# A change to a kernel

A Trainium2 kernel in raw Bass. Each change is traced through the code before it is run; then its result is given, and at the end why.

## The inputs

From the reference program:

~~~python
kernel_name = 'mk_lm_tower_d1_tok_ids1024_r4_e086c0'
~~~

The reference program's inputs, by name, type and shape:

~~~text
x: int32 [4, 2048]
L0_tok_emb_0: float32 [5000, 256]
L0_tok_proj_0: float32 [256, 256]
L0_tok_emb_1: float32 [5000, 64]
L0_tok_proj_1: float32 [256, 64]
L0_tok_emb_2: float32 [15000, 16]
L0_tok_proj_2: float32 [256, 16]
L0_tok_emb_3: float32 [7000, 4]
L0_tok_proj_3: float32 [256, 4]
L0_attn_Wq: float32 [256, 256]
L0_attn_Wk: float32 [256, 256]
L0_attn_Wv: float32 [256, 256]
L0_attn_Wo: float32 [256, 256]
L0_attn_fmq_w: float32 [32, 32]
L0_attn_fmq_b: float32 [32]
L0_attn_fmk_w: float32 [32, 32]
L0_attn_fmk_b: float32 [32]
L0_attn_rms_w: float32 [32]
L0_ffn_router_prob: float32 [4, 512, 4]
L0_ffn_norm_w: float32 [256]
L0_ffn_norm_b: float32 [256]
L0_ffn_q_w: float32 [256, 256]
L0_ffn_q_b: float32 [256]
L0_ffn_k_w: float32 [256, 256]
L0_ffn_k_b: float32 [256]
L0_ffn_v_w: float32 [256, 256]
L0_ffn_v_b: float32 [256]
L0_ffn_o_w: float32 [256, 256]
L0_ffn_o_b: float32 [256]
~~~

## The kernel

This version passes the check below. Parts that the changes do not touch are left out, as marked.

~~~python
import concourse.bass as bass
from concourse import mybir
from contextlib import ExitStack
import numpy as np
F32 = mybir.dt.float32
F32R = mybir.dt.float32r
I32 = mybir.dt.int32
ALU = mybir.AluOpType
ACT = mybir.ActivationFunctionType
AX = mybir.AxisListType
P = 128
B, T, D, H, E = 4, 2048, 256, 8, 4
DH = D // H
KD = D // P
NB = T // E
TB = NB // P
CUT = [0, 5000, 10000, 25000, 32000]
# ... lines 18 to 22 left out
PAIRS = H // 2
NK = [2, 1, 1, 1]
MK = [[128, 128], [128], [64], [32]]
class Chain:
    def __init__(self, eng, sem):
        self.eng, self.sem, self.k = eng, sem, 0
    def link(self, ins):
        self.k += 1
        ins.then_inc(self.sem, 1)
        self.eng.wait_ge(self.sem, self.k)
def rsqrt(dve, chain, out, v, half):
    chain.link(dve.tensor_scalar(out.bitcast(I32), v.bitcast(I32), -0.5, float(0x5F3759DF),
                                 ALU.mult, ALU.add))
    for step in range(3):
        chain.link(dve.tensor_tensor(half, v, out, ALU.mult))
        chain.link(dve.scalar_tensor_tensor(half, half, -0.5, out, ALU.mult, ALU.mult))
        chain.link(dve.scalar_tensor_tensor(out, half, 1.5, out, ALU.add, ALU.mult))
def split_product(pe, out, left, right, first, last):
# ... lines 41 to 47 stand in the diff
            return ctx.enter_context(nc.sbuf_tensor(name, shape, dt))
        sems = {}
        def sem(name):
            if name not in sems:
                sems[name] = ctx.enter_context(nc.semaphore("s1_" + name))
            return sems[name]
        bank = [ctx.enter_context(nc.psum_tensor(f"tb{i}", [P, 512], F32)) for i in range(8)]
        ident = sb("ident", [P, P])
        mask = sb("mask", [P, 4, P])
        bq_feat = sb("bq_feat", [P, 1])
        bk_feat = sb("bk_feat", [P, 1])
# ... lines 59 to 64 stand in the diff
        member = sb("member", [P, 4, B * T // P])
        s_proj = [sb(f"s_proj{i}", [P, 3, D], F32R) for i in range(2)]
# ... lines 67 to 74 left out
        def index_block(dve, f, par):
            dve.tensor_copy(idx_blk[:, par, :, :], index[:, :, 4 * f:4 * f + 4]).then_inc(sem("indexed"), 1)
# ... lines 77 to 83 left out
        with ExitStack() as setup:
            def tmp(name, shape, dt=F32):
                return setup.enter_context(nc.sbuf_tensor(name, shape, dt))
# ... lines 87 to 97 left out
            wo_s = tmp("wo_s", [P, KD, D])
# ... lines 99 to 105 stand in the diff
                loaded_splits.append(([x[:, 0:2, :] for x in s_proj], proj_t[:, 0:2, :]))
                loaded_splits.append(([x[0:TAIL, 2, :] for x in s_proj], proj_t[0:TAIL, 2, :]))
                loaded_splits.append(([x[:, :, :] for x in s_wo], wo_s[:, :, :]))
                combined_splits = [([x[:, k, :] for x in dst], bank[2 * k + i][:, :])
                                   for k in range(KD) for i, dst in enumerate((s_wq, s_wk))]
                rows = lambda w: w.rearrange("(k p) n -> p k n", p=P)
                column = lambda v: v.rearrange("(p a) -> p a", a=1)
                @block.sync
                def _(sp):
                    sp.dma_start(tokens[:, :], a["tokens"]).then_inc(sem("tokens_loaded"), 16)
                    loads = [(wq_rows[:, :, :], rows(a["Wq"])), (wk_rows[:, :, :], rows(a["Wk"])),
                             (wv_t[:, :, :], rows(a["Wv_t"])), (fq_t[:, :, :], rows(a["q_w_t"])),
                             (fk_t[:, :, :], rows(a["k_w_t"])), (fv_t[:, :, :], rows(a["v_w_t"])),
# ... lines 119 to 125 stand in the diff
                    for dst, src in loads:
                        sp.dma_start(dst, src).then_inc(sem("loaded"), 16)
                @block.gpsimd
                def _(pool):
                    pool.memset(ident[:, :], 0.0).then_inc(sem("const"), 1)
                    pool.memset(mask[:, :, :], 1.0).then_inc(sem("const"), 1)
                    pool.wait_ge(sem("const"), 2)
                    pool.affine_select(out=ident[:, :], in_=ident[:, :], compare_op=ALU.not_equal, fill=1.0,
                                       base=0, pattern=[[-1, P]], channel_multiplier=1).then_inc(sem("const"), 1)
                    pool.affine_select(out=mask[:, :, :], in_=mask[:, :, :], compare_op=ALU.is_ge, fill=0.0,
                                       base=0, pattern=[[0, 4], [1, P]], channel_multiplier=-1)\
                        .then_inc(sem("const"), 1)
                    pool.wait_ge(sem("indexed"), 1)
                    gather(pool, 0)
                @block.scalar
                def _(act):
# ... lines 142 to 146 left out
                    for j in range(4):
                        rows32 = slice(DH * j, DH * j + DH)
                        for dst, src in ((rms_col, "rms_w"), (bq_feat, "fmq_b"), (bk_feat, "fmk_b")):
                            act.dma_start(dst[rows32, :], column(a[src])).then_inc(sem("by_head_loaded"), 16)
# ... lines 151 to 196 left out
                def _(pe):
                    pe.wait_ge(sem("negated"), 2)
                    pe.wait_ge(sem("loaded"), LOADS * 16)
                    for k in range(KD):
                        for j in range(KD):
                            pe.matmul(bank[2 * k][:, j * 256:j * 256 + 256], wq_rows[:, j, k * P:k * P + P],
                                      fm_q[:, :, :, :].rearrange("p a b c -> p (a b c)"), start=True, stop=True)
                            last = pe.matmul(bank[2 * k + 1][:, j * 256:j * 256 + 256],
                                             wk_rows[:, j, k * P:k * P + P],
                                             fm_k[:, :, :, :].rearrange("p a b c -> p (a b c)"),
                                             start=True, stop=True)
                        last.then_inc(sem("feat_w"), 1)
# ... lines 209 to 232 left out
        h1 = sb("h1", [P, TB, D])
        resid = sb("resid", [P, TB, D])
# ... lines 235 to 237 left out
        hi = sb("hi", [P, 4, NB], F32R)
        lo = sb("lo", [P, 4, NB], F32R)
        v2 = sb("v2", [P, TB, D])
        BLOCKS = B * E
# ... lines 242 to 247 stand in the diff
            old, new, far = n - 1 >= 0, n + 1 < BLOCKS, n + 2 < BLOCKS
# ... lines 249 to 284 left out
        def filled(*use):
            return sem(f"bank{turning[use] % 3}_filled"), turning[use] // 3 + 1
        def emptied(*use):
            return sem(f"bank{turning[use] % 3}_emptied"), turning[use] // 3 + 1
        with nc.Block() as block:
            @block.gpsimd
            def _(pool):
# ... lines 292 to 302 stand in the diff
                    gather(pool, f % 2)
# ... lines 304 to 311 left out
            @block.sync
            def _(sp):
                for n in range(BLOCKS):
# ... lines 315 to 321 stand in the diff
                        sp.dma_start(scr["hi"][row, :, cols], hi[:, j, :].bitcast(F32)).then_inc(sem("hi_stored"), 16)
                        sp.wait_ge(*emptied("qk", n, j))
                        sp.dma_start(scr["lo"][row, :, cols], lo[:, j, :].bitcast(F32)).then_inc(sem("lo_stored"), 16)
                    for half in range(2):
                        sp.wait_ge(*emptied("v2", n, half))
# ... lines 327 to 333 stand in the diff
            @block.tensor
            def _(pe):
                def claim(*use):
                    i = turning[use]
                    if i >= 3:
                        pe.wait_ge(sem(f"bank{i % 3}_emptied"), i // 3)
                    return bank[i % 3]
                def fill(mm, *use):
                    mm.then_inc(filled(*use)[0], 1)
# ... lines 343 to 484 left out
                def values(n):
                    e = n % E
                    for half in range(2):
                        out = claim("v2", n, half)
                        for tile in (2 * half, 2 * half + 1):
                            for k, m in enumerate(MK[e]):
                                mm = split_product(pe, out[:, (tile % 2) * D:(tile % 2) * D + D],
                                                   [x[0:m, k, tile * P:tile * P + P] for x in xn_t],
                                                   [x[0:m, k, :] for x in s_fv], k == 0, k == NK[e] - 1)
                        fill(mm, "v2", n, half)
# ... lines 495 to 703 left out
            def _(dve):
# ... lines 705 to 794 left out
                        dve.wait_ge(sem("resid_ready"), n)
# ... lines 796 to 818 left out
                def values(n):
                    if n:
                        dve.wait_ge(sem("v2_stored"), 32 * n)
                    for half in range(2):
                        dve.wait_ge(*filled("v2", n, half))
                        dve.tensor_tensor(v2[:, 2 * half:2 * half + 2, :],
                                          bank_of("v2", n, half)[:, :].rearrange("p (a b) -> p a b", a=2),
                                          fv_b[:, :].unsqueeze(1).broadcast_to([P, 2, D]), ALU.add)\
                            .then_inc(emptied("v2", n, half)[0], 1)
# ... lines 828 to 886 left out
                first_stats()
# ... lines 888 to 925 stand in the diff
        return [(ahead, i % NMAX + a) for a in range(QB)] if ahead < TASKS else []
    seq, seq_last = [], []
    for kt in range(KT):
# ... lines 929 to 934 left out
    NU = len(seq)
# ... lines 936 to 938 left out
    ctx = ExitStack()
    with ctx:
        def sb(name, shape, dt=F32):
            return ctx.enter_context(nc.sbuf_tensor(name, shape, dt))
        sems = {}
        def sem(name):
            if name not in sems:
                sems[name] = ctx.enter_context(nc.semaphore("s2_" + name))
            return sems[name]
        bank = [ctx.enter_context(nc.psum_tensor(f"ab{i}", [P, 512], F32)) for i in range(8)]
        max_bank, score_bank, out_bank, sum_bank = bank[0:3], bank[3:6], bank[6], bank[7]
        qs = [sb(f"qs{i}", [P, T], F32R) for i in range(3)]
        ks = [sb(f"ks{i}", [P, T], F32R) for i in range(SLOTS)]
        vs = [sb(f"vs{i}", [P, KT, DH]) for i in range(SLOTS)]
        probs = sb("probs", [P, RING, T])
        prob_sum = sb("prob_sum", [P, 2, T])
        ones = sb("ones", [P, DH])
        ident2 = sb("ident2", [P, P])
        part_max = sb("part_max", [P, 2, KT, QB])
        max_parts = sb("max_parts", [P, QB, 2])
# ... lines 959 to 981 stand in the diff
                def load_queries(g):
                    if g >= 3:
                        sp.wait_ge(sem("pv_done"), KT * (g - 2))
                    for j, (b, h, e) in enumerate(tasks[g]):
                        row, cols = 4 * b + 2 * (h // 4), slice(DH * (h % 4), DH * (h % 4) + DH)
                        for n, part in enumerate(("hi", "hi", "lo")):
# ... lines 988 to 1009 stand in the diff
                    sp.dma_start(qs[g % 3][ROWS:NEG, r * 512:r * 512 + 512].bitcast(F32),
                                 neg_rows[:, r, :].bitcast(F32))\
# ... lines 1012 to 1050 stand in the diff
                        p = max(p for p in range(NMAX) if p % 3 == i)
# ... lines 1052 to 1065 stand in the diff
                    mm.then_inc(sem("sum_done"), 1)
                def sem_base(g):
                    return QB + NU * g
                def values(g, kt):
# ... lines 1070 to 1092 stand in the diff
                        i = order.index(unit)
                        if i >= 3:
# ... lines 1095 to 1098 left out
                    for kt in range(KT):
                        made = max_units(g, kt)
                        for j in range(QB):
                            if kt == 0 and j == 0:
                                if g == 0:
                                    pe.wait_ge(sem("unit_emptied"), QB)
                                pe.wait_ge(sem("rows_loaded"), 48 * (g + 1))
# ... lines 1106 to 1112 stand in the diff
                            if i < len(order) and order[i][0] == "maxima":
                                maxima(g + 1, order[i][1], through(order[i]))
                            if made:
# ... lines 1116 to 1128 stand in the diff
                        r = i // KT - 1
# ... lines 1130 to 1140 stand in the diff
                    act.wait_ge(sem("unit_done"), count)
                    act.copy(neg_rows[:, r, :], src[0:8, 0:P]).then_inc(sem("unit_emptied"), 1)
                def copy_out(g):
                    act.wait_ge(sem("pv_done"), KT * (g + 1))
# ... lines 1145 to 1151 stand in the diff
                        if unit == ("scores", 1, 0) and g:
                            copy_out(g - 1)
                        if unit == ("scores", INVERT_AT + 1, 2) and g:
                            spread(g - 1)
                        count = QB + NU * g + i + 1
                        if unit[0] == "maxima":
                            maxima_rows(score_bank[i % 3], unit[1], count)
# ... lines 1159 to 1175 stand in the diff
                    turn(g)
                copy_out(TASKS - 1)
                spread(TASKS - 1)
            @block.gpsimd
            def _(pool):
# ... lines 1181 to 1202 stand in the diff
            @block.vector
            def _(dve):
                def reduce_unit(g, i):
                    qt, j = i // QB, i % QB
# ... lines 1207 to 1210 left out
                    if i % KT == KT - 1:
                        dve.wait_ge(sem("max_reduced"), NMAX * g + i + 1)
                        part = part_max[:, r % 2, QB * r:QB * r + QB, :]
                        whole, rounded = max_parts[:, :, 0], max_parts[:, :, 1].bitcast(F32R)
                        dve.tensor_reduce(neg[:, r % 2, 0, :].bitcast(F32R), part, AX.X, ALU.max, negate=True)
                        dve.tensor_reduce(whole, part, AX.X, ALU.max, negate=True).then_inc(sem("row_max"), 1)
                        dve.tensor_reduce(rounded, part, AX.X, ALU.max).then_inc(sem("row_max"), 1)
                        dve.wait_ge(sem("row_max"), 2 * (QB * g + r) + 2)
                        dve.tensor_reduce(neg[:, r % 2, 1, :], max_parts[:, :, :], AX.X, ALU.add)\
# ... lines 1220 to 1236 stand in the diff
                            back(g - 1)
                    if g:
                        dve.wait_ge(sem("out_ready"), g)
                for i in range(NMAX + QB * LEAD):
                    reduce_unit(i // NMAX, i % NMAX)
                for g in range(TASKS):
# ... lines 1243 to 1349 stand in the diff
    scr = {
        "hi": scratch("scr_hi", (B * 2 * 2, P, T)),
# ... lines 1352 to 1364 stand in the diff
    "proj_0_t": "L0_tok_proj_0", "proj_1_t": "L0_tok_proj_1", "proj_2_t": "L0_tok_proj_2",
# ... lines 1366 to 1392 left out
~~~

## The check

Each version is built for the chip and then run in the instruction-level simulator with its race detector on. The run must end, and the outputs must be finite and agree with the reference within bounds. A version can fail by a data race, a semaphore race, a deadlock, NaN or inf, wrong values, a read of memory that it has not written, or a refusal by the build. The simulator fills memory that was never written with NaN and refuses most reads of bytes that still belong to an earlier tile.

## Change 1, to the kernel above

~~~diff
--- before.py
+++ after.py
@@ -41,7 +41,7 @@
     pe.matmul(out, left[0], right[0], start=first, stop=False)
     pe.matmul(out, left[0], right[1], start=False, stop=False)
     return pe.matmul(out, left[1], right[0], start=False, stop=last)
-def token_stage(nc, a, scr):
+def token_stage(nc, a, scr, out):
     ctx = ExitStack()
     with ctx:
         def sb(name, shape, dt=F32):
@@ -59,6 +59,7 @@
         fq_b = sb("fq_b", [P, KD])
         fk_b = sb("fk_b", [P, KD])
         fv_b = sb("fv_b", [P, D])
+        fo_b = sb("fo_b", [P, D])
         nw = sb("nw", [P, KD])
         nb = sb("nb", [P, KD])
         index = sb("index", [P, 4, B * T // P], I32)
@@ -99,7 +100,7 @@
             fq_t = tmp("fq_t", [P, KD, D])
             fk_t = tmp("fk_t", [P, KD, D])
             fv_t = tmp("fv_t", [P, KD, D])
-            LOADS = 20
+            LOADS = 21
             with nc.Block() as block:
                 loaded_splits = [([x[:, :, :] for x in dst], src[:, :, :]) for dst, src in (
                     (s_wv, wv_t), (s_fq, fq_t), (s_fk, fk_t), (s_fv, fv_t))]
@@ -119,7 +120,8 @@
                              (wo_t[:, :, :], rows(a["Wo_t"])),
                              (proj_t[:, 0:2, :], rows(a["proj_0_t"])), (proj_t[0:64, 2, :], a["proj_1_t"]),
                              (proj_t[64:80, 2, :], a["proj_2_t"]), (proj_t[80:84, 2, :], a["proj_3_t"]),
-                             (fv_b[:, :], a["v_b"].rearrange("(a n) -> a n", a=1).broadcast_to([P, D]))]
+                             (fv_b[:, :], a["v_b"].rearrange("(a n) -> a n", a=1).broadcast_to([P, D])),
+                             (fo_b[:, :], a["o_b"].rearrange("(a n) -> a n", a=1).broadcast_to([P, D]))]
                     for dst, src in [(fq_b, "q_b"), (fk_b, "k_b"), (nw, "norm_w"), (nb, "norm_b")]:
                         loads += [(dst[:, k:k + 1], column(a[src][k * P:(k + 1) * P])) for k in range(KD)]
                     assert len(loads) == LOADS
@@ -242,6 +244,9 @@
         QK = [[0, 1, 2, 3] if e == 0 else [0, 2, 3] for e in range(E)]
         def qk_before(n):
             return sum(len(QK[i % E]) for i in range(n))
+        def resid_before(n):
+            return sum(1 if i % E == 0 else 2 for i in range(n))
+        rows_out = out.rearrange("b (e t p) d -> b e p t d", e=E, p=P)
         def tiles_before(n):
             return sum(NK[i % E] for i in range(n))
         def bank_order(n):
@@ -292,11 +297,16 @@
                 def residual(n):
                     pool.wait_ge(sem("x2_stats"), n + 1)
                     if n:
-                        pool.wait_ge(sem("resid_stored"), 16 * n)
+                        pool.wait_ge(sem("resid_stored"), 16 * resid_before(n))
                     for tile in range(TB):
                         ins = pool.tensor_scalar(resid[:, tile, :], h1[:, tile, :], res_scale[:, tile:tile + 1],
                                                  shift_2[:, 0, tile:tile + 1], ALU.mult, ALU.add)
-                    ins.then_inc(sem("resid_ready"), 1)
+                    ins.then_inc(sem("resid_made"), 1)
+                    pool.wait_ge(sem("resid_made"), n + 1)
+                    m = D >> n % E
+                    pool.tensor_tensor(resid[:, :, 0:m], resid[:, :, 0:m],
+                                       fo_b[:, 0:m].unsqueeze(1).broadcast_to([P, TB, m]), ALU.add)\
+                        .then_inc(sem("resid_ready"), 1)
                 def next_gather(f):
                     pool.wait_ge(sem("indexed"), f + 1)
                     pool.wait_ge(*filled("emb_t", f - 2, 2))
@@ -315,7 +325,10 @@
                     b, e = n // E, n % E
                     cols = slice(e * NB, e * NB + NB)
                     sp.wait_ge(sem("resid_ready"), n + 1)
-                    sp.dma_start(scr["resid"][n, :, :, :], resid[:, :, :]).then_inc(sem("resid_stored"), 16)
+                    m = D >> e
+                    sp.dma_start(scr["resid"][n, :, :, 0:m], resid[:, :, 0:m]).then_inc(sem("resid_stored"), 16)
+                    if e:
+                        sp.dma_start(rows_out[b, e, :, :, m:D], resid[:, :, m:D]).then_inc(sem("resid_stored"), 16)
                     for i, j in enumerate(QK[e]):
                         row = 4 * b + 2 * (j % 2) + j // 2
                         sp.wait_ge(sem("hi_ready"), qk_before(n) + i + 1)
@@ -327,7 +340,7 @@
                     for k in range(KD):
                         sp.dma_start(scr["v"][8 * b + 4 * k + e, :, :, :], v2[:, :, k * P:k * P + P])\
                             .then_inc(sem("v2_stored"), 16)
-                sp.wait_ge(sem("resid_stored"), 16 * BLOCKS)
+                sp.wait_ge(sem("resid_stored"), 16 * resid_before(BLOCKS))
                 sp.wait_ge(sem("hi_stored"), 16 * qk_before(BLOCKS))
                 sp.wait_ge(sem("lo_stored"), 16 * qk_before(BLOCKS))
                 sp.wait_ge(sem("v2_stored"), 32 * BLOCKS)
@@ -888,38 +901,72 @@
                 first_normed(1)
                 for n in range(BLOCKS + 1):
                     turn(n)
-def attention_stage(nc, a, scr, prefetch):
+def attention_stage(nc, a, scr, out):
     KT = T // P
     QB = T // 512
     SCALE = float(D) ** -0.5
     RING = 8
-    BY_PE = [9, 11, 12, 14, 15]
-    BY_POOL = [k for k in range(KT) if k not in BY_PE]
-    NADD = len(BY_POOL) - 1
     NMAX = KT * QB
     LEAD = 2
-    SLOTS = 7
-    TOTAL_AT, INVERT_AT, BACK_AT, OUT_AFTER = 3, 4, 6, 4
+    SLOTS = 8
+    TOTAL_AT, INVERT_AT, BACK_AT, OUT_AFTER, PROJECT_AT = 2, 3, 5, 3, 8
     ROWS = 3 * DH
     NEG = ROWS + 2
-    second = [(b, 1, e) for b in range(B) for e in range(3)]
+    def four(b, h, e):
+        return [(b, h + i, e) for i in range(4)]
+    LATE = B - 1
+    fill_up = [(LATE, 0, 2), (LATE, 1, 2), (LATE, 0, 3)]
     tasks = []
-    for b in range(B):
-        tasks.append([(b, 0, e) for e in range(E)])
-        tasks.append([(b, h, e) for h in (2, 3) for e in range(2)])
-        tasks.append([(b, h, 0) for h in range(4, H)])
-        if b:
-            tasks.append(second[4 * b - 4:4 * b])
+    for b in range(LATE):
+        tasks += [four(b, 0, 0), four(b, 0, 1), [(b, 0, 2), (b, 1, 2), (b, 0, 3), fill_up[b]], four(b, 4, 0)]
+    tasks += [four(LATE, 0, 0), four(LATE, 0, 1), four(LATE, 4, 0)]
     assert sorted(x for task in tasks for x in task) == \
         sorted((b, h, e) for b in range(B) for e in range(E) for h in range(H >> e))
     TASKS = len(tasks)
-    heads, load_of = [], []
+    def by_pe(g):
+        return [11, 12, 13, 14, 15] if g < TASKS - 1 else [7, 9, 11, 12, 13, 14, 15]
+    def by_pool(g):
+        return [kt for kt in range(KT) if kt not in by_pe(g)]
+    NADD = len(by_pool(0)) - 1
+    loads, load_of = [], []
     for g, task in enumerate(tasks):
-        mine = sorted({(b, h) for b, h, e in task})
-        load_of.append([len(heads) + mine.index((b, h)) for b, h, e in task])
-        heads += [(g, b, h) for b, h in mine]
-    slot_of = [[m % SLOTS for m in loads] for loads in load_of]
-    round_of = [[m // SLOTS + 1 for m in loads] for loads in load_of]
+        mine = []
+        for b, h, e in task:
+            have = [m for m, (g0, g1, b1, h1) in enumerate(loads) if (b1, h1) == (b, h) and g1 >= g - 1]
+            if have:
+                loads[have[0]] = (loads[have[0]][0], g, b, h)
+            else:
+                have = [len(loads)]
+                loads.append((g, g, b, h))
+            mine.append(have[0])
+        load_of.append(mine)
+    slot, after = [], []
+    for m, (g0, g1, b, h) in enumerate(loads):
+        if m < SLOTS:
+            slot.append(m)
+            after.append(None)
+        else:
+            last = {slot[i]: i for i in range(m)}
+            oldest = min(last.values(), key=lambda i: (loads[i][1], i))
+            assert loads[oldest][1] <= g0 - (3 if m == load_of[g0][0] else 2)
+            slot.append(slot[oldest])
+            after.append(loads[oldest][1])
+    round_of = [slot[:m + 1].count(slot[m]) for m in range(len(loads))]
+    def projection(g):
+        b, h, e = tasks[g][0]
+        if e == 0:
+            return [[("res0", (b, 0), tiles, slice(0, P), ("whole", h // 4), D)] for tiles in ((0, 1), (2, 3))]
+        tiles = (0, 1, 2, 3)
+        if e == 1:
+            return [[("res1", (b, 1), tiles, slice(0, P), ("whole", 0), D // 2)]]
+        lb, lh, le = tasks[g][3]
+        return [[("res2", (b, 2), tiles, slice(0, 2 * DH), ("whole", 0), D // 4),
+                 ("res3", (b, 3), tiles, slice(2 * DH, 3 * DH), ("again", 0), D // 8)],
+                [(f"late{le}", (lb, le), tiles, slice(3 * DH, 4 * DH), ("again", lh), D >> le)]]
+    units_before = [sum(len(projection(i)) for i in range(g)) for g in range(TASKS + 1)]
+    done_in = {part[1]: g for g in range(TASKS) for unit in projection(g) for part in unit}
+    begun_in = {part[1]: g for g in reversed(range(TASKS)) for unit in projection(g) for part in unit}
+    name_of = {part[1]: part[0] for g in range(TASKS) for unit in projection(g) for part in unit}
     def max_units(g, kt):
         i = QB * (kt + LEAD)
         ahead = g + 1 + i // NMAX
@@ -959,23 +1006,18 @@
         neg = sb("neg", [P, 2, 2, QB])
         neg_rows = sb("neg_rows", [8, QB, P], F32R)
         o_raw = sb("o_raw", [P, 512])
-        sums_t = sb("sums_t", [P, 512])
+        wide = sb("wide", [P, 512])
         inv = sb("inv", [P, 512 // DH])
-        inv_wide = sb("inv_wide", [P, 512 // DH, DH])
         inv_rows = sb("inv_rows", [P, 512])
         o_out = sb("o_out", [P, 512])
-        with nc.Block() as block:
-            @block.vector
-            def _(dve):
-                dve.memset(ones[:, :], 1.0)
-                for k in ks:
-                    dve.memset(k[ROWS:NEG, :].bitcast(F32), 1.0)
-            @block.gpsimd
-            def _(pool):
-                pool.memset(ident2[:, :], 0.0).then_inc(sem("zero"), 1)
-                pool.wait_ge(sem("zero"), 1)
-                pool.affine_select(out=ident2[:, :], in_=ident2[:, :], compare_op=ALU.not_equal, fill=1.0,
-                                   base=0, pattern=[[-1, P]], channel_multiplier=1)
+        w_t = sb("ow_t", [P, KD, D])
+        w_again = sb("ow_again", [P, 2, 2 * DH])
+        res = {f"res{e}": sb(f"res{e}", [P, TB, D >> e]) for e in range(E)}
+        res.update({f"late{e}": sb(f"late{e}", [P, TB, D >> e]) for e in (2, 3)})
+        rows_out = out.rearrange("b (e t p) d -> b e p t d", e=E, p=P)
+        def residual(part):
+            name, block, tiles = part[0:3]
+            return res[name][:, tiles[0]:tiles[-1] + 1, :]
         with nc.Block() as block:
             @block.sync
             def _(sp):
@@ -988,22 +1030,33 @@
                             sp.dma_start(qs[g % 3][DH * n:DH * n + DH, j * 512:j * 512 + 512].bitcast(F32),
                                          scr[part][row, cols, e * NB:e * NB + NB]).then_inc(sem(f"q_loaded{g % 3}"), 16)
                 def load_head(m):
-                    g, b, h = heads[m]
-                    slot = m % SLOTS
-                    if m >= SLOTS:
-                        sp.wait_ge(sem("pv_done"), KT * (heads[m - SLOTS][0] + 1))
+                    g0, g1, b, h = loads[m]
+                    if after[m] is not None:
+                        sp.wait_ge(sem("pv_done"), KT * (after[m] + 1))
                     row, cols = 4 * b + 2 * (h // 4) + 1, slice(DH * (h % 4), DH * (h % 4) + DH)
                     for n, part in enumerate(("hi", "lo", "hi")):
-                        sp.dma_start(ks[slot][DH * n:DH * n + DH, :].bitcast(F32), scr[part][row, cols, :])\
-                            .then_inc(sem(f"k_loaded{slot}"), 16)
+                        sp.dma_start(ks[slot[m]][DH * n:DH * n + DH, :].bitcast(F32), scr[part][row, cols, :])\
+                            .then_inc(sem(f"k_loaded{slot[m]}"), 16)
                     for e in range(E):
-                        sp.dma_start(vs[slot][:, TB * e:TB * e + TB, :],
-                                     scr["v"][8 * b + 4 * (h // 4) + e, :, :, cols]).then_inc(sem(f"v_loaded{slot}"), 16)
+                        sp.dma_start(vs[slot[m]][:, TB * e:TB * e + TB, :],
+                                     scr["v"][8 * b + 4 * (h // 4) + e, :, :, cols])\
+                            .then_inc(sem(f"v_loaded{slot[m]}"), 16)
+                def load_residuals(g):
+                    for block in sorted(block for block in begun_in if begun_in[block] == g):
+                        name, (b, e) = name_of[block], block
+                        before = [other for other in done_in if name_of[other] == name and done_in[other] < g]
+                        if before:
+                            sp.wait_ge(sem(name + "_stored"), 16 * len(before))
+                        sp.dma_start(res[name][:, :, :], scr["resid"][4 * b + e, :, :, 0:D >> e])\
+                            .then_inc(sem(name + "_loaded"), 16)
                 def store(g):
-                    sp.wait_ge(sem("out_ready"), g + 1)
-                    for j, (b, h, e) in enumerate(tasks[g]):
-                        sp.dma_start(scr["attn"][8 * b + 4 * (h // 4) + e, DH * (h % 4):DH * (h % 4) + DH, :],
-                                     o_out[DH * j:DH * j + DH, :]).then_inc(sem("out_stored"), 16)
+                    done = sorted(block for block in done_in if done_in[block] == g)
+                    if done:
+                        sp.wait_ge(sem("projected_added"), units_before[g + 1])
+                    for b, e in done:
+                        name = name_of[b, e]
+                        sp.dma_start(rows_out[b, e, :, :, 0:D >> e], res[name][:, :, :])\
+                            .then_inc(sem(name + "_stored"), 16)
                 def maxima(g, r):
                     sp.wait_ge(sem("unit_emptied"), r + 1 if g == 0 else
                                QB + NU * (g - 1) + seq.index(("maxima", r)) + 1)
@@ -1012,39 +1065,47 @@
                         .then_inc(sem("rows_loaded" if r < QB - 1 else "last_rows_loaded"), 16)
                 made = [0]
                 def load_heads(goal, done):
-                    while made[0] < len(heads) and heads[made[0]][0] <= goal and \
-                            (made[0] < SLOTS or heads[made[0] - SLOTS][0] <= done):
+                    while made[0] < len(loads) and loads[made[0]][0] <= goal and \
+                            (after[made[0]] is None or after[made[0]] <= done):
                         load_head(made[0])
                         made[0] += 1
                 def turn(g):
                     load_heads(g + 2, g - 1)
                     if g and g + 2 < TASKS:
                         load_queries(g + 2)
+                    if g:
+                        load_residuals(g - 1)
                     for r in range(QB):
-                        if r == QB // 2 and g:
-                            store(g - 1)
                         if g + 1 < TASKS:
                             maxima(g + 1, r)
-                load_queries(0)
+                    if g:
+                        store(g - 1)
                 load_heads(0, -1)
                 load_queries(1)
                 load_heads(1, -1)
                 load_queries(2)
                 load_heads(2, -1)
+                sp.dma_start(w_t[:, :, :], a["o_w_t"].rearrange("(k p) n -> p k n", p=P)).then_inc(sem("w_loaded"), 16)
+                for h, q in ((0, 2), (0, 3), (1, 3)):
+                    sp.dma_start(w_again[DH * q:DH * q + DH, h, :], a["o_w_t"][DH * h:DH * h + DH, 0:2 * DH])\
+                        .then_inc(sem("w_loaded"), 16)
                 for r in range(QB):
                     maxima(0, r)
                 for g in range(TASKS):
                     turn(g)
-                prefetch(sp)
+                load_residuals(TASKS - 1)
                 store(TASKS - 1)
-                sp.wait_ge(sem("out_stored"), 16 * QB * TASKS)
+                for name in res:
+                    sp.wait_ge(sem(name + "_stored"), 16 * sum(name_of[block] == name for block in name_of))
             @block.tensor
             def _(pe):
                 def max_unit(g, i):
-                    if i == 0:
-                        pe.wait_ge(sem(f"q_loaded{g % 3}"), 192 * (g // 3 + 1))
+                    if g == 0 and i % KT == 0:
+                        pe.wait_ge(sem(f"first_q_loaded{i // KT}"), 48)
+                    elif i == 0:
+                        pe.wait_ge(sem(f"q_loaded{g % 3}"), 192 * (g // 3 + (g % 3 > 0)))
                     if i % KT == 0:
-                        pe.wait_ge(sem(f"k_loaded{slot_of[g][i // KT]}"), 48 * round_of[g][i // KT])
+                        pe.wait_ge(sem(f"k_loaded{slot[load_of[g][i // KT]]}"), 48 * round_of[load_of[g][i // KT]])
                     if i >= 3:
                         pe.wait_ge(sem("max_reduced"), NMAX * g + i - 2)
                     elif g:
@@ -1052,14 +1113,14 @@
                         pe.wait_ge(sem("max_reduced"), NMAX * (g - 1) + p + 1)
                     qt, j = i // QB, i % QB
                     pe.matmul(max_bank[i % 3][:, :], qs[g % 3][0:ROWS, qt * P:qt * P + P],
-                              ks[slot_of[g][qt // QB]][0:ROWS, j * 512:j * 512 + 512], start=True, stop=True)\
+                              ks[slot[load_of[g][qt // QB]]][0:ROWS, j * 512:j * 512 + 512], start=True, stop=True)\
                         .then_inc(sem("max_done"), 1)
                 def maxima(g, r, out):
                     pe.wait_ge(sem("neg_ready"), QB * g + r + 1)
                     pe.transpose(out[0:8, 0:P], neg[:, r % 2].rearrange("p a q -> p (a q)"),
                                  ident2[:, :]).then_inc(sem("unit_done"), 1)
                 def total(g):
-                    pe.wait_ge(sem("pool_added"), NADD * (g + 1))
+                    pe.wait_ge(sem("pool_added"), NADD * g + len(by_pool(g)) - 1)
                     for j in range(QB):
                         mm = pe.matmul(sum_bank[DH * j:DH * j + DH, :], ones[:, :],
                                        prob_sum[:, g % 2, j * 512:j * 512 + 512], start=False, stop=True)
@@ -1070,23 +1131,39 @@
                     s = (seq_last if g == TASKS - 1 else seq).index(("scores", kt, QB - 1))
                     pe.wait_ge(sem("unit_emptied"), sem_base(g) + s + 1)
                     if kt == 0:
-                        for slot, n in sorted(set(zip(slot_of[g], round_of[g]))):
-                            pe.wait_ge(sem(f"v_loaded{slot}"), 64 * n)
+                        for m in sorted(set(load_of[g])):
+                            pe.wait_ge(sem(f"v_loaded{slot[m]}"), 64 * round_of[m])
                         if g:
                             pe.wait_ge(sem("o_copied"), g)
                     for j in range(QB):
-                        mm = pe.matmul(out_bank[DH * j:DH * j + DH, :], vs[slot_of[g][j]][:, kt, :],
+                        mm = pe.matmul(out_bank[DH * j:DH * j + DH, :], vs[slot[load_of[g][j]]][:, kt, :],
                                        probs[:, kt % RING, j * 512:j * 512 + 512],
                                        start=(kt == 0), stop=(kt == KT - 1))
                     mm.then_inc(sem("pv_done"), 1)
                 def sums(g, kt):
-                    if kt == BY_PE[0] and g:
+                    if kt == by_pe(g)[0] and g:
                         pe.wait_ge(sem("sum_read"), g)
+                        if g < TASKS - 1:
+                            pe.wait_ge(sem("projected_added"), units_before[g])
                     for j in range(QB):
                         mm = pe.matmul(sum_bank[DH * j:DH * j + DH, :], ones[:, :],
                                        probs[:, kt % RING, j * 512:j * 512 + 512],
-                                       start=(kt == BY_PE[0]), stop=False)
+                                       start=(kt == by_pe(g)[0]), stop=False)
                     mm.then_inc(sem("tile_summed"), 1)
+                def project(g, u, out):
+                    pe.wait_ge(sem("out_ready"), g + 1)
+                    if g == 0 and u == 0:
+                        pe.wait_ge(sem("w_loaded"), 64)
+                    if units_before[g] + u:
+                        pe.wait_ge(sem("projected_added"), units_before[g] + u)
+                    at = 0
+                    for name, block, tiles, rows, (kind, i), m in projection(g)[u]:
+                        w = w_t[rows, i, 0:m] if kind == "whole" else w_again[rows, i, 0:m]
+                        for tile in tiles:
+                            mm = pe.matmul(out[:, at:at + m], o_out[rows, tile * P:tile * P + P], w,
+                                           start=True, stop=True)
+                            at += m
+                    mm.then_inc(sem("projected"), 1)
                 def turn(g):
                     order = seq_last if g == TASKS - 1 else seq
                     def through(unit):
@@ -1106,7 +1183,7 @@
                             if kt == 0 and j == QB - 1:
                                 pe.wait_ge(sem("last_rows_loaded"), 16 * (g + 1))
                             out = through(("scores", kt, j))
-                            pe.matmul(out[:, :], ks[slot_of[g][j]][0:NEG, kt * P:kt * P + P],
+                            pe.matmul(out[:, :], ks[slot[load_of[g][j]]][0:NEG, kt * P:kt * P + P],
                                       qs[g % 3][0:NEG, j * 512:j * 512 + 512], start=True, stop=True)\
                                 .then_inc(sem("unit_done"), 1)
                             i = order.index(("scores", kt, j)) + 1
@@ -1116,13 +1193,18 @@
                                 max_unit(*made[j])
                         if kt >= 1:
                             values(g, kt - 1)
-                            if kt - 1 in BY_PE:
+                            if kt - 1 in by_pe(g):
                                 sums(g, kt - 1)
                         elif g:
                             values(g - 1, KT - 1)
                             sums(g - 1, KT - 1)
                         if kt == TOTAL_AT and g:
                             total(g - 1)
+                        if g and 0 <= kt - PROJECT_AT < len(projection(g - 1)):
+                            if kt == PROJECT_AT:
+                                pe.wait_ge(sem("sum_read"), g)
+                            project(g - 1, kt - PROJECT_AT, sum_bank if g < TASKS - 1 else max_bank[0])
+                pe.wait_ge(sem("ident_made"), 1)
                 for i in range(NMAX + QB * LEAD):
                     max_unit(i // NMAX, i % NMAX)
                     if i % KT == QB - 1 and i > KT:
@@ -1130,11 +1212,14 @@
                         if r == QB - 1:
                             pe.wait_ge(sem("unit_emptied"), 1)
                         maxima(0, r, score_bank[(NU - QB + r) % 3])
+                pe.wait_ge(sem("ones_made"), 1 + SLOTS)
                 for g in range(TASKS):
                     turn(g)
                 values(TASKS - 1, KT - 1)
                 sums(TASKS - 1, KT - 1)
                 total(TASKS - 1)
+                for u in range(len(projection(TASKS - 1))):
+                    project(TASKS - 1, u, max_bank[0])
             @block.scalar
             def _(act):
                 def maxima_rows(src, r, count):
@@ -1145,7 +1230,7 @@
                     act.copy(o_raw[:, :], out_bank[:, :]).then_inc(sem("o_copied"), 1)
                 def spread(g):
                     act.wait_ge(sem("inv_ready"), g + 1)
-                    act.copy(inv_wide[:, :, :], inv[:, :].unsqueeze(2).broadcast_to([P, 512 // DH, DH]))\
+                    act.copy(wide[:, :].rearrange("p (a b) -> p a b", b=DH), inv[:, :].unsqueeze(2).broadcast_to([P, 512 // DH, DH]))\
                         .then_inc(sem("inv_spread"), 1)
                 def turn(g):
                     for i, unit in enumerate(seq_last if g == TASKS - 1 else seq):
@@ -1159,17 +1244,19 @@
                             continue
                         kt, j = unit[1], unit[2]
                         old = (kt - RING) % KT
-                        if j == 0 and old in BY_POOL:
-                            adds = max(BY_POOL.index(old), 1)
-                            if kt >= RING:
-                                act.wait_ge(sem("pool_added"), NADD * g + adds)
-                            elif g:
-                                act.wait_ge(sem("pool_added"), NADD * (g - 1) + adds)
+                        of = g if kt >= RING else g - 1
+                        if j == 0 and of >= 0 and old in by_pool(of):
+                            act.wait_ge(sem("pool_added"), NADD * of + max(by_pool(of).index(old), 1))
                         act.wait_ge(sem("unit_done"), count)
                         act.activation(probs[:, kt % RING, j * 512:j * 512 + 512], score_bank[i % 3][:, :],
                                        ACT.Exp, scale=SCALE).then_inc(sem("unit_emptied"), 1)
                     if g:
                         act.wait_ge(sem("out_ready"), g)
+                for j, (b, h, e) in enumerate(tasks[0]):
+                    row, cols = 4 * b + 2 * (h // 4), slice(DH * (h % 4), DH * (h % 4) + DH)
+                    for n, part in enumerate(("hi", "hi", "lo")):
+                        act.dma_start(qs[0][DH * n:DH * n + DH, j * 512:j * 512 + 512].bitcast(F32),
+                                      scr[part][row, cols, e * NB:e * NB + NB]).then_inc(sem(f"first_q_loaded{j}"), 16)
                 for r in range(QB):
                     maxima_rows(score_bank[(NU - QB + r) % 3], r, r + 1)
                 for g in range(TASKS):
@@ -1181,22 +1268,30 @@
                 def normalise(g):
                     pool.wait_ge(sem("o_copied"), g + 1)
                     pool.wait_ge(sem("inv_back"), g + 1)
+                    if g:
+                        pool.wait_ge(sem("projected"), units_before[g])
                     pool.tensor_tensor(o_out[:, :], o_raw[:, :], inv_rows[:, :], ALU.mult)\
                         .then_inc(sem("out_ready"), 1)
                 def turn(g):
                     acc = prob_sum[:, g % 2, :]
-                    for n in range(1, len(BY_POOL)):
-                        kt = BY_POOL[n]
+                    for n in range(1, len(by_pool(g))):
+                        kt = by_pool(g)[n]
                         s = (seq_last if g == TASKS - 1 else seq).index(("scores", kt, QB - 1))
                         pool.wait_ge(sem("unit_emptied"), QB + NU * g + s + 1)
-                        other = probs[:, BY_POOL[0] % RING, :] if n == 1 else acc
+                        other = probs[:, by_pool(g)[0] % RING, :] if n == 1 else acc
                         pool.tensor_tensor(acc, other, probs[:, kt % RING, :], ALU.add)\
                             .then_inc(sem("pool_added"), 1)
                         if n == OUT_AFTER and g:
                             normalise(g - 1)
                         pool.wait_ge(sem("pool_added"), NADD * g + n)
-                    if g:
-                        pool.wait_ge(sem("out_stored"), 16 * QB * g)
+                pool.memset(ident2[:, :], 0.0).then_inc(sem("zero"), 1)
+                pool.wait_ge(sem("zero"), 1)
+                pool.affine_select(out=ident2[:, :], in_=ident2[:, :], compare_op=ALU.not_equal, fill=1.0,
+                                   base=0, pattern=[[-1, P]], channel_multiplier=1).then_inc(sem("ident_made"), 1)
+                pool.wait_ge(sem("ident_made"), 1)
+                for i, rows in enumerate([ones[:, :]] + [k[ROWS:NEG, :].bitcast(F32) for k in ks]):
+                    pool.memset(rows, 1.0).then_inc(sem("ones_made"), 1)
+                    pool.wait_ge(sem("ones_made"), i + 1)
                 for g in range(TASKS):
                     turn(g)
                 normalise(TASKS - 1)
@@ -1220,17 +1315,33 @@
                             .then_inc(sem("neg_ready"), 1)
                 def invert(g):
                     dve.wait_ge(sem("sum_done"), g + 1)
-                    dve.transpose(sums_t[:, :], sum_bank[:, :]).then_inc(sem("sum_read"), 1)
+                    dve.transpose(wide[:, :], sum_bank[:, :]).then_inc(sem("sum_read"), 1)
                     dve.wait_ge(sem("sum_read"), g + 1)
-                    dve.reciprocal(inv[:, :], sums_t[:, 0:512:DH]).then_inc(sem("inv_ready"), 1)
+                    dve.reciprocal(inv[:, :], wide[:, 0:512:DH]).then_inc(sem("inv_ready"), 1)
                 def back(g):
                     dve.wait_ge(sem("inv_spread"), g + 1)
-                    dve.transpose(inv_rows[:, :], inv_wide[:, :, :].rearrange("p a b -> p (a b)"))\
+                    dve.transpose(inv_rows[:, :], wide[:, :])\
                         .then_inc(sem("inv_back"), 1)
+                def project(g, u, src):
+                    n = units_before[g] + u
+                    dve.wait_ge(sem("projected"), n + 1)
+                    if n:
+                        dve.wait_ge(sem("projected_added"), n)
+                    at = 0
+                    for part in projection(g)[u]:
+                        name, block, tiles, m = part[0], part[1], part[2], part[5]
+                        dve.wait_ge(sem(name + "_loaded"), 16 * sum(
+                            name_of[other] == name and begun_in[other] <= begun_in[block] for other in name_of))
+                        wide_m = src[:, at:at + len(tiles) * m].rearrange("p (t m) -> p t m", m=m)
+                        ins = dve.tensor_tensor(residual(part), wide_m, residual(part), ALU.add)
+                        at += len(tiles) * m
+                    ins.then_inc(sem("projected_added"), 1)
                 def turn(g):
                     for kt in range(KT):
                         for of, i in max_units(g, kt):
                             reduce_unit(of, i)
+                        if g and 0 <= kt - PROJECT_AT < len(projection(g - 1)):
+                            project(g - 1, kt - PROJECT_AT, sum_bank if g < TASKS - 1 else max_bank[0])
                         if kt == INVERT_AT and g:
                             invert(g - 1)
                         if kt == BACK_AT and g:
@@ -1243,107 +1354,8 @@
                     turn(g)
                 invert(TASKS - 1)
                 back(TASKS - 1)
-class OutputBuffers:
-    def __init__(self, nc, ctx, a, scr):
-        self.a, self.scr = a, scr
-        self.w_t = ctx.enter_context(nc.sbuf_tensor("ow_t", [P, KD, D], F32))
-        self.bias = ctx.enter_context(nc.sbuf_tensor("o_bias", [P, D], F32))
-        self.res = [[ctx.enter_context(nc.sbuf_tensor(f"res0{e}", [P, TB, D], F32)) for e in range(E)]]
-        self.weights = ctx.enter_context(nc.semaphore("s3_weights"))
-        self.res_loaded = [[ctx.enter_context(nc.semaphore(f"s3_res_loaded{i}{e}")) for e in range(E)]
-                           for i in range(2)]
-    def load_residual(self, eng, b, i, e):
-        eng.dma_start(self.res[i][e][:, :, :], self.scr["resid"][bass.ds(4 * b + e, 1)]
-                      .rearrange("a p t d -> (a p) t d")).then_inc(self.res_loaded[i][e], 16)
-    def prefetch(self, eng):
-        eng.dma_start(self.w_t[:, :, :], self.a["o_w_t"].rearrange("(k p) n -> p k n", p=P))\
-            .then_inc(self.weights, 16)
-        eng.dma_start(self.bias[:, :], self.a["o_b"].rearrange("(a n) -> a n", a=1).broadcast_to([P, D]))\
-            .then_inc(self.weights, 16)
-        for e in range(E):
-            self.load_residual(eng, 0, 0, e)
-def output_stage(nc, scr, out, early):
-    ctx = ExitStack()
-    with ctx:
-        def sb(name, shape, dt=F32):
-            return ctx.enter_context(nc.sbuf_tensor(name, shape, dt))
-        sems = {}
-        def sem(name):
-            if name not in sems:
-                sems[name] = ctx.enter_context(nc.semaphore("s3_" + name))
-            return sems[name]
-        bank = [ctx.enter_context(nc.psum_tensor(f"ob{i}", [P, 2, D], F32)) for i in range(8)]
-        w_t, bias, res = early.w_t, early.bias, early.res
-        res.append([sb(f"res1{e}", [P, TB, D]) for e in range(E)])
-        attn = [[sb(f"attn{j}{e}", [P, NK[e], NB]) for e in range(E)] for j in range(2)]
-        rows = out.rearrange("b (e t p) d -> (b e) p t d", e=E, p=P)
-        with nc.Block() as block:
-            @block.sync
-            def _(sp):
-                def load(b, j, e):
-                    for k, m in enumerate(MK[e]):
-                        sp.dma_start(attn[j][e][0:m, k, :], scr["attn"][bass.ds(8 * b + 4 * k + e, 1), 0:m, :]
-                                     .rearrange("a d q -> (a d) q")).then_inc(sem(f"attn_loaded{j}{e}"), 16)
-                for j in range(2):
-                    for e in range(E):
-                        load(j, j, e)
-                        if j:
-                            early.load_residual(sp, j, j, e)
-                with sp.Fori(1, B // 2) as i:
-                    for j in range(2):
-                        for e in range(E):
-                            sp.wait_ge(sem(f"stored{j}{e}"), 16 * i)
-                            load(2 * i + j, j, e)
-                            early.load_residual(sp, 2 * i + j, j, e)
-            @block.scalar
-            def _(act):
-                with act.Fori(0, B // 2) as i:
-                    for j in range(2):
-                        for e in range(E):
-                            n = 8 * i + 4 * j + e
-                            act.wait_ge(sem("sum_ready"), n + 1)
-                            act.dma_start(rows[bass.ds(n, 1)].rearrange("a p t d -> (a p) t d"),
-                                          res[j][e][:, :, :]).then_inc(sem(f"stored{j}{e}"), 16)
-                for j in range(2):
-                    for e in range(E):
-                        act.wait_ge(sem(f"stored{j}{e}"), 16 * B // 2)
-            @block.tensor
-            def _(pe):
-                pe.wait_ge(early.weights, 32)
-                def batch(i, j, first):
-                    for e in range(E):
-                        m = D >> e
-                        pe.wait_ge(sem(f"attn_loaded{j}{e}"), 16 * NK[e] * (i + 1))
-                        if not first:
-                            pe.wait_ge(sem("sum_ready"), 8 * i + 4 * j + e - 3)
-                        for tile in range(TB):
-                            for k, mk in enumerate(MK[e]):
-                                mm = pe.matmul(bank[2 * e + tile // 2][:, tile % 2, 0:m],
-                                               attn[j][e][0:mk, k, tile * P:tile * P + P], w_t[0:mk, k, 0:m],
-                                               start=(k == 0), stop=(k == NK[e] - 1))
-                        mm.then_inc(sem("proj_done"), 1)
-                batch(0, 0, True)
-                batch(0, 1, False)
-                with pe.Fori(1, B // 2) as i:
-                    batch(i, 0, False)
-                    batch(i, 1, False)
-            @block.vector
-            def _(dve):
-                dve.wait_ge(early.weights, 32)
-                with dve.Fori(0, B // 2) as i:
-                    for j in range(2):
-                        for e in range(E):
-                            n, m = 8 * i + 4 * j + e, D >> e
-                            dve.wait_ge(early.res_loaded[j][e], 16 * (i + 1))
-                            dve.tensor_tensor(res[j][e][:, :, 0:m], res[j][e][:, :, 0:m],
-                                              bias[:, 0:m].unsqueeze(1).broadcast_to([P, TB, m]), ALU.add)\
-                                .then_inc(sem("biased"), 1)
-                            dve.wait_ge(sem("biased"), n + 1)
-                            dve.wait_ge(sem("proj_done"), n + 1)
-                            for half in range(2):
-                                x = res[j][e][:, 2 * half:2 * half + 2, 0:m]
-                                ins = dve.tensor_tensor(x, bank[2 * e + half][:, :, 0:m], x, ALU.add)
-                            ins.then_inc(sem("sum_ready"), 1)
+                for u in range(len(projection(TASKS - 1))):
+                    project(TASKS - 1, u, max_bank[0])
 def build(nc, a, out):
     def scratch(name, shape):
         return nc.dram_tensor(name, shape, F32, kind="Internal").ap()
@@ -1352,13 +1364,9 @@
         "lo": scratch("scr_lo", (B * 2 * 2, P, T)),
         "v": scratch("scr_v", (B * 2 * E, P, TB, P)),
         "resid": scratch("scr_resid", (B * E, P, TB, D)),
-        "attn": scratch("scr_attn", (B * 2 * E, P, NB)),
     }
-    token_stage(nc, a, scr)
-    with ExitStack() as ctx:
-        early = OutputBuffers(nc, ctx, a, scr)
-        attention_stage(nc, a, scr, early.prefetch)
-        output_stage(nc, scr, out, early)
+    token_stage(nc, a, scr, out)
+    attention_stage(nc, a, scr, out)
 _ARRAYS = {
     "tokens": None,
     "emb_0": "L0_tok_emb_0", "emb_1": "L0_tok_emb_1", "emb_2": "L0_tok_emb_2", "emb_3": "L0_tok_emb_3",
~~~

### Trace

**Step 1. The diff in order.**
- Signature: `token_stage` gains `out`.
- `fo_b` [P, D] is added; `LOADS` goes from 20 to 21; one more bias load.
- `resid_before`, `rows_out`.
- Pool `residual`: `resid_made`, then a bias add in place, then `resid_ready`.
- SP: one or two `resid_stored` stores per block; final wait changed.
- Attention tables: 8 slots, new tasks, `by_pe`/`by_pool`, `slot`/`after`/`round_of`, `projection`.
- Buffers: `wide` replaces `sums_t` and `inv_wide`; `w_t`, `w_again`, `res`; the memset block is removed.
- SP: heads, residual loads, stores. PE: `first_q_loaded`, `project`. ACT: queries of task 0. Pool: memsets, `normalise`. DVE: `project`.
- The output stage and `scr["attn"]` are removed.

**Step 2. Token stage.** The load list has 7 + 4 + 1 + 1 + 8 = 21 entries, equal to `LOADS`. Is `resid` read before it is written? Pool waits `resid_made >= n + 1` between the four tile writes and the add, which also covers the Q7 rule. Stores for n=0,1,2 number 1,2,2; before n=2 Pool waits 16 * 3 = 48, and no store of n=2 can be issued earlier. For e=1, columns 0:128 go to scratch and 128:256 to `out`. Stage two writes `0:D >> e`, so the columns are disjoint and complete. `fo_b` outlives the setup, whose PE waits `LOADS * 16`.

**Step 3. Tasks and slots.** There are 15 tasks. Heads per e total 8, 4, 2 and 1 for every batch, with `fill_up` supplying batch 3, so the assert holds. Loads by hand: m0-3 (tasks 0-1, m0 and m1 to 2), m4 (2), m5-8 (3), m9-12 (4 on), m13 (6), m14-17 (7), m18-21 (8 on), m22 (10), m23-26 (11), m27-30 (12-13), m31-34 (14). Tight evictions, among others:
- m8 takes m2's slot: 1 <= 3-2.
- m9 takes m3's: 1 <= 4-3.
- m17 takes m11's: 5 <= 5.
- m18 takes m12's: 5 <= 5.
- m26 takes m20's: 9 <= 9.
- m27 takes m21's: 9 <= 9.
- m31 takes m23's: 11 <= 11.

Every assert passes.

**Step 4. Could a head load be stuck behind its user?** First heads are wanted at kt=14 of turn g0-2; `load_heads(g + 2, g - 1)` issues them there, with `after <= g0-3`. Other heads issue in turn g0-1 at the latest, waiting at most for `pv_done` of task g0-2, which PE finishes at kt=0 of that turn; head 1 is wanted at kt=2. No cycle.

**Step 5. Query counts.** Task 0 uses `first_q_loaded{j}`, 3 DMAs = 48. For g=3 the wait is 192 * (1 + 0), its first load on `q_loaded0`; g=1 and g=2 wait 192, g=4 waits 384. All match.

**Step 6. Removed block.** Who orders `ident2`, `ones` and the ones rows of `ks`? PE waits `ident_made >= 1` before any transpose and `ones_made >= 1 + SLOTS` = 9 before scores; Pool makes 1 + 8 increments. Rows 96:98 are disjoint from the loads of rows 0:96.

**Step 7. `sum_bank` shared.** In turn g, `total(g-1)` is at kt=2, DVE `invert` at 3, projection at kt=8 and 9 after `sum_read >= g`. `sums(g, 11)` runs at kt=12 after `projected_added >= units_before[g]`. In turn 14 sums begin at kt=8, but projection there uses `max_bank[0]`. Its last max readings precede `neg_ready`, which PE awaited for the maxima transposes, and `max_units(14, kt)` is empty. Projection matmuls each use `start=True` and never accumulate, so clearing the bank's bits does no harm.

**Step 8. Projection operands.** e=0: 2 tiles * 256 = 512 columns. e=1: 4 * 128 = 512. e=2 task: 4 * 64 + 4 * 32 = 384, then a late unit of 256 or 128. `w_again[64:96, 0]` and `[96:128, 0]` hold weight rows 0:32; `[96:128, 1]` holds 32:64. These match heads (b,0,3), (3,0,2), (3,0,3) and (3,1,2). Four DMAs give 64. DVE takes one PSUM input and one SBUF input of equal shape.
Row tiles 0:64 and 64:96 write one bank back to back. The Trainium skill's PSUM page reports a collision for different row tiles of one tiling mode on the chip; these have different heights. It remains a risk on silicon, and only a small one for this check.

**Step 9. `wide`, `o_out`, `o_raw`.** The ACT write to `wide` follows `inv_ready`, after the reciprocal's read. `back` waits `inv_spread`. The next `invert` comes after `out_ready`, which implies `inv_back`. `normalise(g)` waits `projected >= units_before[g]`, covering earlier readers of `o_out`. ACT waits `out_ready` before the next `copy_out`.

**Step 10. Pool sums.** Turns 0-13 make 10 adds, turn 14 makes 8; `total(14)` waits 140 + 8 = 148. ACT at kt=0..2 waits on the previous task's indices 8..10; at kt=8 it waits `10g + 1`. Pool stalls in `normalise` after add 3 until DVE kt=5, while ACT first needs add 4 at kt=12. PE's projection at kt=8 finds `out_ready` reachable.

**Step 11. Residuals.** `load_residuals(4)` in SP turn 5 waits `res0_stored >= 16`, issued by `store(3)` in turn 4. DVE counts: `res0` for batch 1 waits 32. `late2` loads at task 2, adds at 2 and 6, and is stored once. Final store counts are 4, 4, 3, 3, 1, 1 = 16 blocks. PE unit 1 at kt=9 waits for DVE's unit 0 add, which depends only on PE's kt=8.

**Step 12. Space in bytes.** qs 24576, ks 65536, vs 16384, probs 65536, prob_sum 16384 make 188416. ones, ident2, part_max, max_parts, neg and neg_rows add 3296: 191712. Four 2048 rows plus inv 64: 199968. w_t and w_again 2560: 202528. res 7680 and late 1536: 211744. The limit is about 212,800, leaving about 1,100 bytes. The earlier version held 191776 + 19456 = 211232, so growth is 512.

**Step 13. Weighing.** No certain fault appears. The riskiest new access is the projection into `sum_bank`, closed by `pe.wait_ge(sem("projected_added"), units_before[g])` and `sum_read`. Residual doubts are the thin space margin and the mixed row tiles. The forecast is a pass.

Verdict before the run: it passes the check (chance of passing: 80 in 100).

### Result

The version passed the check. It also gave the right result on a Trainium2 chip.

## Why change 1 passed

A near version deadlocked:

~~~text
DeadlockException: Deadlock detected!
simulate(): machine quiescent with 23 timeline(s) still parked — deadlock:
  core 0 I-12752: parked on SemWait { wait: SyncWait { sync_type: semaphore, id: 182, ant_name: Some("s2_res0_stored"), wait_mode: sem_ge_imm, wait_value: Some(16), wait_reg: None }, receive_overhead_ns: 0 }
  core 0 I-15270: parked on SemWait { wait: SyncWait { sync_type: semaphore, id: 163, ant_name: Some("s2_rows_loaded"), wait_mode: sem_ge_imm, wait_value: Some(288), wait_reg: None }, receive_overhead_ns: 12 }
[cut]
~~~

From that version to this one:

~~~diff
--- before.py
+++ after.py
@@ -920,5 +920,5 @@
     for b in range(LATE):
         tasks += [four(b, 0, 0), four(b, 0, 1), [(b, 0, 2), (b, 1, 2), (b, 0, 3), fill_up[b]], four(b, 4, 0)]
-    tasks += [four(LATE, 4, 0), four(LATE, 0, 0), four(LATE, 0, 1)]
+    tasks += [four(LATE, 0, 0), four(LATE, 0, 1), four(LATE, 4, 0)]
     assert sorted(x for task in tasks for x in task) == \
         sorted((b, h, e) for b in range(B) for e in range(E) for h in range(H >> e))
@@ -949,5 +949,5 @@
             last = {slot[i]: i for i in range(m)}
             oldest = min(last.values(), key=lambda i: (loads[i][1], i))
-            assert loads[oldest][1] < g0
+            assert loads[oldest][1] <= g0 - (3 if m == load_of[g0][0] else 2)
             slot.append(slot[oldest])
             after.append(loads[oldest][1])
@@ -1074,11 +1074,11 @@
                     if g and g + 2 < TASKS:
                         load_queries(g + 2)
+                    if g:
+                        load_residuals(g - 1)
                     for r in range(QB):
-                        if r == QB // 2 and g >= 2:
-                            store(g - 2)
-                        if r == QB // 2:
-                            load_residuals(g)
                         if g + 1 < TASKS:
                             maxima(g + 1, r)
+                    if g:
+                        store(g - 1)
                 load_heads(0, -1)
                 load_queries(1)
@@ -1094,5 +1094,5 @@
                 for g in range(TASKS):
                     turn(g)
-                store(TASKS - 2)
+                load_residuals(TASKS - 1)
                 store(TASKS - 1)
                 for name in res:
~~~

SP issues its DMAs in code order, so a wait on SP also holds back everything printed after it. `res["res0"]` is reused when block (1, 0) begins at task 4, and `load_residuals(4)` must wait `res0_stored >= 16`. Only `store(3)` posts that increment, because block (0, 0) is done in task 3.

Here `store(g - 1)` ends each turn, so `store(3)` is issued in SP turn 4. `load_residuals(g - 1)` makes the waiting load in turn 5. `store(3)` waits for the projection that PE and DVE run in turn 4, and all of `maxima(5, r)` has been issued before it on SP.

The near version called `load_residuals(g)` at `r == QB // 2` of turn g, and `store(g - 2)` just before it. In turn 4 SP therefore waited for `store(3)`, which its own turn 5 would issue. That is the parked `s2_res0_stored` wait for 16. `maxima(5, 2)` stood behind it, so `rows_loaded` had at most 48 * 5 + 32 = 272, while PE at the start of turn 5 needs 48 * 6 = 288. That is the other printed wait.

The code and the message decide this rule. The first two hunks reorder the last tasks and tighten the slot assertion; the printed waits do not depend on either.

The trace in hindsight. Step 11 decided it: `load_residuals(4)` in turn 5, `store(3)` in turn 4. The weighing then named `sum_bank` as the riskiest access and left out the order on SP, where the near version broke. Step 4's "No cycle" covers head loads but does not mention the stores on the same queue.

Step 11 is false where it says the unit 0 add "depends only on PE's kt=8". DVE also waits `name + "_loaded"`, an SP load issued near the start of that turn or in an earlier turn, and any earlier `projected_added`.

The recounted slot table, add counts and 211744 bytes hold. The build settles the space margin. For step 8's mixed row tiles, the chip run gave the right result; that is an observation for this kernel, not a guarantee.

To carry over. When one queue both stores a buffer and reloads it behind a wait on that store, find the turn that issues each, and check that the store comes first and that nothing needed to reach it is queued behind the wait.
